# Two-layer cross-attention, self-attention and mixture-of-experts forward pass on one NeuronCore

A Trainium2 kernel in raw Bass, and a series of changes to it. Each change is traced through the code, then its result is given.

The kernel runs six stages over 512 token rows, with hand-written programs for the sync, PE, ACT, Pool and DVE engines that meet only through semaphores. In `l1_xattn` each of 8 batches attends to 1601 keys, cut into 13 tiles and four chunks of 4, 3, 3 and 3 tiles. PE projects keys into banks 0 and 1, DVE copies them to `k1f`, ACT squares them and takes the inverse root mean square into `r1`, and the normalised keys are split into a high and a low fp16 part in the two buffers of `k1s`. PE then forms scores in banks 4 to 7, ACT exponentiates them into `p1`, and PE accumulates the weighted values in bank 3. In its loop the semaphores between the compute engines count once or twice per chunk, tile or batch, and the waits on them compute their thresholds from the batch, chunk and tile indices.

## The inputs

The reference program's inputs, by name, type and shape:

~~~text
x: float32 [8, 64, 256]
ctx_2048: float32 [8, 1601, 256]
mask_BxS2_bk0: bool [8, 1601]
L0_xattn_norm_w: float32 [256]
L0_xattn_wq: float32 [256, 256]
L0_xattn_wk: float32 [256, 256]
L0_xattn_wv: float32 [256, 256]
L0_xattn_wo: float32 [256, 256]
L0_xattn_wg: float32 [256, 256]
L0_attn_W_K: float32 [16, 128, 256]
L0_attn_W_Q: float32 [16, 128, 256]
L0_attn_W_V: float32 [16, 128, 256]
L0_attn_W_O: float32 [256, 2048]
L0_ffn_gate_weight: float32 [32, 256]
L0_ffn_gate_up_proj: float32 [32, 192, 256]
L0_ffn_down_proj: float32 [32, 256, 96]
L0_ffn_merge_groups: int32 [32]
L0_ffn_dominant_experts: int32 [8]
L1_xattn_Wq: float32 [256, 256]
L1_xattn_Wk: float32 [256, 256]
L1_xattn_Wv: float32 [256, 256]
L1_attn_w_attn: float32 [256, 288]
L1_attn_w_out: float32 [256, 256]
L1_ffn_Wr: float32 [16, 256]
L1_ffn_bias: float32 [16]
L1_ffn_Wg: float32 [16, 256, 128]
L1_ffn_Wu: float32 [16, 256, 128]
L1_ffn_Wd: float32 [16, 128, 256]
L1_ffn_sWg: float32 [256, 128]
L1_ffn_sWu: float32 [256, 128]
L1_ffn_sWd: float32 [128, 256]
~~~

## The kernel

This version passes the check below. Parts that the changes do not touch are left out, as marked.

~~~python
from contextlib import ExitStack
import concourse.bass as bass
import numpy as np
from concourse import mybir
ALU = mybir.AluOpType
ACT = mybir.ActivationFunctionType
AX = mybir.AxisListType
F32 = mybir.dt.float32
U8 = mybir.dt.uint8
BF16 = mybir.dt.bfloat16
F16 = mybir.dt.float16
I32 = mybir.dt.int32
P = 128
B, S, D = 8, 64, 256
T = B * S
TT = T // P
DC = D // P
S2 = 1601
KT = -(-S2 // P)
S2P = KT * P
NT = B * KT
H0, HD0 = 16, 16
G0 = H0 // 2
HA, HDA = 16, 128
# ... lines 25 to 27 left out
HB, HDB = 16, 16
QKV = (HB + 2) * HDB
E1, I1 = 16, 128
NX = E1 + 1
NCH = 4
CHUNK = [KT * j // NCH + (KT * j % NCH > 0) for j in range(NCH + 1)]
NEG = -1e30
LN_EPS, RMS_EPS = 1e-5, 1e-6
def constants():
# ... lines 37 to 45 left out
    parts = {
# ... lines 47 to 59 left out
        "count": np.arange(NT + 1)[None, :] * np.ones((P, 1)),
        "tile": np.concatenate([p, p // KT], 1),
        "group": np.ones((P, 1)) * np.arange(G)[None, :],
    }
# ... lines 64 to 70 left out
CONST, CONST_AT = constants()
class Chain:
    def __init__(self, eng, sem):
        self.eng, self.sem, self.n, self.loops = eng, sem, 0, []
    def value(self):
        v = self.n
        for var, per in self.loops:
            v = v + var * per
        return v
    def __call__(self, ins):
        ins.then_inc(self.sem, 1)
        self.n += 1
        self.eng.wait_ge(self.sem, self.value())
    def enter(self, var, per):
        self.loops.append((var, per))
        return self.n
    def leave(self, began, count):
        _, per = self.loops.pop()
        assert self.n - began == per, (self.n - began, per)
        self.n = began + per * count
def build(nc, a, out, stages=(1, 2, 3, 4, 5, 6)):
    with ExitStack() as ctx:
        def sb(name, shape, dt=F32):
            return ctx.enter_context(nc.sbuf_tensor(name, shape, dt))
        def sem(name):
            return ctx.enter_context(nc.semaphore(name))
        pair = [ctx.enter_context(nc.psum_tensor(f"banks{2 * i}", [P, 1024], F32)) for i in range(4)]
        bank = [pair[i // 2][:, i % 2 * 512:(i % 2 + 1) * 512] for i in range(8)]
        cst = sb("cst", [P, CONST.shape[1]])
        def const(name):
            lo, hi = CONST_AT[name]
            return cst[:, lo:hi]
# ... lines 103 to 133 left out
        ctx_tile = sb("ctx_tile", [P, DC, P])
        mask_tiles = sb("mask_tiles", [B * KT, P], U8)
        mask_tile = sb("mask_tile", [1, P], U8)
        tile_any = sb("tile_any", [P, 1])
# ... lines 138 to 216 left out
        q1bd = [sb(f"q1bd{k}", [P, DC, 2, 8, S], F16) for k in range(2)]
        k1s = [sb(f"k1s{k}", [P, DC, 2, 4 * P], F16) for k in range(2)]
        k1f = paT[:].rearrange("p u t k -> p u (t k)")
        sq1, r1 = kaT, qaT
        p1 = wa
# ... lines 222 to 238 left out
        r1_ready = sem("r1_ready")
        k1_normed = sem("k1_normed")
        k1_high = sem("k1_high")
        k1_ready = sem("k1_ready")
        v1_projected = sem("v1_projected")
# ... lines 244 to 249 left out
        o1_folded = sem("o1_folded")
        o1T_ready = sem("o1T_ready")
        o1_turned = sem("o1_turned")
        r1_ln = sem("r1_ln")
        v1_copied = sem("v1_copied")
        q1bd_low = sem("q1bd_low")
        wqkv = sb("wqkv", [P, DC, QKV])
        wout = sb("wout", [P, DC, D])
        NR = HB + 1
# ... lines 259 to 283 left out
        NB = 4
# ... lines 285 to 318 left out
        COUNT_AT = 2 * (NT + 1)
        LN_AT = {st: k for k, st in enumerate(stages)}
        N1 = G if 3 in stages else 0
        R1 = 1 if 3 in stages else 0
        block = ctx.enter_context(nc.Block())
        xd = a["x"].rearrange("b s d -> (b s) d").rearrange("(t p) d -> p t d", p=P)
        od = out.rearrange("b s d -> (b s) d").rearrange("(t p) d -> p t d", p=P)
        @block.sync
        def _(sp):
# ... lines 328 to 332 left out
            def l0_xattn():
                def load(i):
                    n = sp.value_load(plan[0:1, bass.ds(i, 1)], min_val=0, max_val=NT - 1)
                    sp.dma_start(ctx_tile[:], a["ctxT"][bass.ds(n, 1), :, :, :].rearrange("n p c k -> p (n c) k"))\
                      .then_inc(ctx_loaded, 16)
                    sp.dma_start(mask_tile[:], a["mask"][bass.ds(n, 1), :]).then_inc(mask_tile_loaded, 16)
                sp.wait_ge(plan_ready, 1)
                n_tiles = sp.value_load(plan[0:1, COUNT_AT:COUNT_AT + 1], min_val=1, max_val=NT)
                load(0)
                with sp.Fori(0, n_tiles) as i:
                    sp.wait_ge(bias_ready, i + 1)
                    sp.wait_ge(kv_projected, i + 1)
                    load(i + 1)
            def l0_attn():
                def load(n, k):
                    sp.dma_start(wa[k][:], a["wa"][bass.ds(n, 1), :, :].rearrange("n p f -> p (n f)")).then_inc(wa_loaded[k], 16)
# ... lines 349 to 361 left out
                def load(n, k):
                    e = sp.value_load(dom[0:1, bass.ds(n, 1)], min_val=0, max_val=E0 - 1)
                    load_expert(a["gu0"], a["dn0"], I0, e, k)
# ... lines 365 to 371 left out
            def l1_xattn():
                sp.dma_start(w1[:], a["w1"]).then_inc(w1_loaded, 16)
                def load(first, n, k):
                    sp.dma_start(ctxc[k][:, 0:n, :, :].rearrange("p t c k -> p t (c k)"),
                                 a["ctxT"][bass.ds(first, n), :, :, :].rearrange("t p c k -> p t (c k)")).then_inc(ctxc_loaded[k], 16)
                for j in range(2):
                    load(CHUNK[j], CHUNK[j + 1] - CHUNK[j], j)
                with sp.Fori(0, B) as b:
                    for j in range(NCH):
                        jj = (j + 2) % NCH
                        bb = b if j + 2 < NCH else (b + 1) % B
                        sp.wait_ge(v1_projected, b * KT + CHUNK[j + 1])
                        load(bb * KT + CHUNK[jj], CHUNK[jj + 1] - CHUNK[jj], j % 2)
            def l1_attn():
                sp.dma_start(wqkv[:], a["wqkv"]).then_inc(wb_loaded, 16)
                sp.dma_start(wout[:], a["wout"]).then_inc(wb_loaded, 16)
# ... lines 388 to 424 left out
        def _(pe):
# ... lines 426 to 434 left out
            def l0_xattn():
# ... lines 436 to 459 left out
                def project(i):
# ... lines 461 to 468 left out
                    mm.then_inc(kv_projected, 1)
                def scores(i):
                    pe.wait_ge(q0bd_ready, i + 1)
                    pe.wait_ge(bias_ready, i + 1)
                    pe.wait_ge(k0_ready, i + 1)
                    for m in range(DC):
                        pe.matmul(bank[2 + m], ones_row[:], tile_bias[:].rearrange("p g k -> p (g k)"),
                                  start=True, stop=False, skip_group_check=True)
                        for g in range(4):
                            mm = pe.matmul(bank[2 + m][:, g * P:(g + 1) * P],
                                           q0bd[:, m, 2 * g:2 * g + 2, :].rearrange("p h q -> p (h q)"),
                                           k0T[:, m, :], start=False, stop=True, skip_group_check=True)
                    mm.then_inc(scored, 1)
                project(0)
                scores(0)
                with pe.Fori(0, n_tiles) as i:
                    pe.wait_ge(v0_ready, i + 1)
# ... lines 486 to 489 left out
                    mm.then_inc(turned, 1)
                    scores(i + 1)
                    pe.wait_ge(pT_act, i + 1)
                    pe.wait_ge(pT_dve, i + 1)
# ... lines 494 to 601 left out
            def l1_ffn():
                pe.wait_ge(router_loaded, 80)
                router(1, wr1, E1)
                pe.wait_ge(we_ready, R1 + 1)
                experts(N1, N1 // NB, E1, I1, True)
            def l1_xattn():
                pe.wait_ge(w1_loaded, 16)
                for m in range(DC):
                    for c in range(DC):
                        mm = pe.matmul(bank[2 + m], w1[:, 0, c, m * P:(m + 1) * P], xnT[:, c, :],
                                       start=(c == 0), stop=(c == DC - 1))
                mm.then_inc(q1_projected, 1)
                pe.wait_ge(q1_squared, 1)
                for m in range(DC):
                    mm = pe.matmul(bank[4 + m], const("mean8"), sq1[:, m, :], start=True, stop=True)
                mm.then_inc(q1_meaned, 1)
                pe.wait_ge(q1_r, 1)
                def project_keys(b, j):
                    k, w = j % 2, CHUNK[j + 1] - CHUNK[j]
                    pe.wait_ge(ctxc_loaded[k], 16 * (b * (NCH // 2) + j // 2 + 1))
                    for m in range(DC):
                        for c in range(DC):
                            mm = pe.matmul(bank[m][:, 0:w * P], w1[:, 1, c, m * P:(m + 1) * P], ctxc[k][:, 0:w, c, :],
                                           start=(c == 0), stop=(c == DC - 1))
                    mm.then_inc(k1_projected, 1)
                def mean_squares(b, j):
                    w = CHUNK[j + 1] - CHUNK[j]
                    pe.wait_ge(k1_squared, b * NCH + j + 1)
                    if j == 1:
                        pe.wait_ge(o1T_ready, b + 1)
                    for m in range(DC):
                        mm = pe.matmul(bank[m][:, 0:w * P], const("mean8"), sq1[:, m, 0:w * P], start=True, stop=True)
                    mm.then_inc(k1_meaned, 1)
                def project_values(b, j, t):
                    if not (isinstance(b, int) and b * KT + t == 0):
                        pe.wait_ge(v1_copied, b * KT + t)
                    for c in range(DC):
                        mm = pe.matmul(bank[2][:, 0:D], ctxc[j % 2][:, t - CHUNK[j], c, :], w1[:, 2, c, :],
                                       start=(c == 0), stop=(c == DC - 1))
                    mm.then_inc(v1_projected, 1)
                def scores(b, j, t):
                    keys, o = min(P, S2 - t * P), (t - CHUNK[j]) * P
                    if t == CHUNK[j]:
                        pe.wait_ge(k1_ready, b * NCH + j + 1)
                    if t == 0:
                        pe.wait_ge(q1bd_ready, b + 1)
                        pe.wait_ge(q1bd_low, b + 1)
                    for m in range(DC):
                        if not (isinstance(b, int) and b * KT + t == 0):
                            pe.wait_ge(p1_ready, b * 2 * KT + 2 * t + m - 1)
                        for h in range(2):
                            for part in range(2):
                                mm = pe.matmul(bank[4 + 2 * m + h][0:keys, :], k1s[j % 2][:, m, h, o:o + keys],
                                               q1bd[part][:, m, h, :, :].rearrange("p h q -> p (h q)"),
                                               start=(part == 0), stop=(part == 1))
                        mm.then_inc(s1_scored, 1)
                def mix(b, j, t):
                    keys = min(P, S2 - t * P)
                    pe.wait_ge(v1_copied, b * KT + t + 1)
                    pe.wait_ge(p1_ready, b * 2 * KT + 2 * t + 2)
                    if t == 0:
                        pe.wait_ge(acc1_copied, b + 1)
                    for g in range(G1):
                        q, s = g % 4, g // 4
                        mm = pe.matmul(bank[3][32 * q:32 * q + 32, s * P:(s + 1) * P], v1[0:keys, j % 2, t - CHUNK[j], g, :],
                                       p1[t % 2][0:keys, g * P:(g + 1) * P], start=(t == 0 and s == 0), stop=(t == KT - 1),
                                       skip_group_check=True)
                    mm.then_inc(p1_used, 1)
                project_keys(0, 0)
                mean_squares(0, 0)
                for t in range(CHUNK[1]):
                    project_values(0, 0, t)
                project_keys(0, 1)
                scores(0, 0, 0)
                with pe.Fori(0, B) as b:
                    for j in range(NCH):
                        b1, j1 = (b, j + 1) if j + 1 < NCH else (b + 1, 0)
                        b2, j2 = (b, j + 2) if j + 2 < NCH else (b + 1, j + 2 - NCH)
                        values = list(range(CHUNK[j1], CHUNK[j1 + 1]))
                        for t in range(CHUNK[j], CHUNK[j + 1]):
                            if t == CHUNK[j]:
                                mean_squares(b1, j1)
                            elif t + 1 == CHUNK[j + 1]:
                                project_keys(b2, j2)
                            if t + 1 < KT:
                                scores(b, j if t + 1 < CHUNK[j + 1] else j + 1, t + 1)
                            for _ in range(2 if t == CHUNK[j] + 1 else 1):
                                if values:
                                    project_values(b1, j1, values.pop(0))
                            mix(b, j, t)
                        assert not values
                    scores(b + 1, 0, 0)
                    pe.wait_ge(acc1_copied, b + 2)
                    pe.wait_ge(k1_copied, (b + 1) * NCH + 2)
                    for s in range(4):
                        mm = pe.transpose(bank[0][:, s * P:(s + 1) * P], acc1[:, s * P:(s + 1) * P], ident)
                    mm.then_inc(acc1_turned, 1)
                    pe.wait_ge(on1_ready, b + 1)
                    for c in range(DC):
                        mm = pe.matmul(bank[1][:, c * S:(c + 1) * S],
                                       on1[:, 8 * c:8 * c + 8, :].rearrange("p g j -> p (g j)"), const("fold"),
                                       start=True, stop=True)
                    mm.then_inc(o1_folded, 1)
                pe.wait_ge(o1T_ready, B + 1)
                pe.wait_ge(v1_copied, B * KT + CHUNK[1])
                for c in range(DC):
                    for i in range(TT):
                        mm = pe.transpose(bank[i][:, c * P:(c + 1) * P], o1T[:, c, i * P:(i + 1) * P], ident)
                mm.then_inc(o1_turned, 1)
            def l1_attn():
                pe.wait_ge(wb_loaded, 32)
                for t in range(TT):
                    for c in range(DC):
                        mm = pe.matmul(bank[2 + t][:, 0:QKV], xnT[:, c, t * P:(t + 1) * P], wqkv[:, c, :],
                                       start=(c == 0), stop=(c == DC - 1))
                    mm.then_inc(qkv_projected, 1)
                def turn_qk(t):
# ... lines 719 to 725 left out
                    pe.transpose(bank[0][:, 2 * P:3 * P], krep[:, t, :, :].rearrange("p h d -> p (h d)"), ident)\
                      .then_inc(qk_turned, 1)
                def scores(j):
                    t, m, h = j // 4, j // 2 % 2, j % 2
                    if j % 4 == 0:
                        pe.wait_ge(qbT_ready, t + 1)
                        pe.wait_ge(kbd_ready, t + 1)
                    if j >= 2:
                        pe.wait_ge(b_maxed, j - 1)
                    pe.matmul(bank[6 + j % 2], qbT[:, m, t * P:(t + 1) * P],
                              kbd[t % 2][:, 4 * h:4 * h + 4, :].rearrange("p h k -> p (h k)"), start=True, stop=True)\
                      .then_inc(b_scored, 1)
                def mix(j):
                    t = j // 4
                    pe.wait_ge(b_normed, j + 1)
                    if j >= 1:
                        pe.wait_ge(pbT_ready, j)
                    for h in range(4):
                        mm = pe.transpose(bank[1][:, h * P:(h + 1) * P], pa[:, j % 2, h, :], ident)
                    mm.then_inc(b_turned, 1)
                    pe.wait_ge(pbT_ready, j + 1)
                    if j >= 4 and j % 4 == 0:
                        pe.wait_ge(ob_ready, t)
                    for h in range(4):
                        k = (j % 4 * 4 + h) * HDB
                        mm = pe.matmul(bank[2][:, k:k + HDB], paT[:, j % 2, h, :], vb[:, t, :], start=True, stop=True)
                    mm.then_inc(b_mixed, 1)
# ... lines 753 to 766 left out
                for j in range(4 * TT + 1):
                    if j < 4 * TT:
                        scores(j)
                    if j % 4 == 1 and j // 4 + 1 < TT:
                        turn_qk(j // 4 + 1)
                    if j >= 1:
                        mix(j - 1)
                    if j >= 4 and j % 4 == 0:
                        project(j // 4 - 1)
# ... lines 776 to 795 left out
        def _(act):
            chain = Chain(act, act_chain)
            def rsqrt(dst, src, bias, scale=1.0):
                chain(act.activation(lnv[:], src, ACT.Ln, bias=bias, scale=scale))
                return act.activation(dst, lnv[:], ACT.Exp, scale=-0.5)
            def layernorm(stage):
# ... lines 802 to 808 left out
                if stage == 1:
                    act.wait_ge(w0_loaded, 32)
                    act.activation(xnT[:, 0, :], bank[0], ACT.Copy, scale=normw[:, 0:1]).then_inc(xnT_act, 1)
                else:
                    act.activation(xnT[:, 0, :], bank[0], ACT.Copy).then_inc(xnT_act, 1)
            def l0_xattn():
                act.wait_ge(q0_projected, 1)
                for m in range(DC):
                    act.activation(q0T[:, m, :], bank[2 + m], ACT.Copy, scale=HD0 ** -0.5).then_inc(q0T_ready, 1)
                act.wait_ge(gate_projected, 1)
                for i in range(TT):
                    e = act.activation(gate[:, i, :], bank[4 + i][:, 0:D], ACT.Exp, scale=-1.0)
                e.then_inc(gate_exp, 1)
                act.wait_ge(plan_ready, 1)
                n_tiles = act.value_load(plan[0:1, COUNT_AT:COUNT_AT + 1], min_val=1, max_val=NT)
                def copy_k(i):
                    act.wait_ge(kv_projected, i + 1)
                    act.activation(k0T[:].rearrange("p m k -> p (m k)"), bank[0][:, 0:D], ACT.Copy).then_inc(k0_ready, 1)
                copy_k(0)
                with act.Fori(0, n_tiles) as i:
                    act.wait_ge(shifted, i + 1)
                    act.activation(probs0[:], probs0[:], ACT.Exp).then_inc(exped, 1)
                    act.activation(alpha[:], m_step[:], ACT.Exp).then_inc(alpha_ready, 1)
                    copy_k(i + 1)
                    act.wait_ge(turned, i + 1)
                    act.activation(probs0T[:, 0:4, :].rearrange("p g k -> p (g k)"), bank[4], ACT.Copy).then_inc(pT_act, 1)
                act.wait_ge(o_folded, 1)
                act.activation(o0T[:, 0, :], bank[0], ACT.Copy).then_inc(o0T_ready, 1)
            def l0_attn():
                with act.Fori(0, HA // 4) as i:
                    for k in range(2):
                        n = i * 2 + k
                        for u in range(2):
                            act.wait_ge(kqa_projected, 2 * n + u + 1)
                            act.activation(kaT[:, u, :], bank[3 * u], ACT.Copy)
                            act.activation(qaT[:, u, :], bank[3 * u + 1], ACT.Copy).then_inc(kqa_ready, 1)
                        for u in range(2):
                            act.wait_ge(a_maxed, 2 * n + u + 1)
# ... lines 847 to 850 left out
                        for u in range(2):
                            act.wait_ge(a_turned, 2 * n + u + 1)
                            act.activation(paT[:, u, :, :].rearrange("p t q -> p (t q)"), bank[3 * u], ACT.Copy).then_inc(paT_ready, 1)
            def router(r):
                act.wait_ge(r_shifted, r * R1 + 1)
                ne = (E0, E1)[r]
                act.activation(pr[:, :, 0:ne], pr[:, :, 0:ne], ACT.Exp).then_inc(r_exped, 1)
            def experts(n0, count, width, one_more):
                def silu(k, n):
                    act.wait_ge(e_projected, n + 1)
                    act.activation(hid[k][0:width, :], bank[2 * (k % 2)][0:width, :], ACT.Silu).then_inc(silu_ready, 1)
                with act.Fori(0, count // NB) as i:
                    for k in range(NB):
                        silu(k, n0 + i * NB + k)
                if one_more:
                    silu(0, n0 + count)
            def l1_xattn():
                def mean_rsqrt(first, w, n):
                    for m in range(DC):
                        act.activation(r1[:, m, 0:w], bank[first + m][:, 0:w], ACT.Ln, bias=eps[:, 1:2]).then_inc(r1_ln, 1)
                    act.wait_ge(r1_ln, n)
                    return act.activation(r1[:, :, 0:w], r1[:, :, 0:w], ACT.Exp, scale=-0.5)
                act.wait_ge(q1_projected, 1)
                for m in range(DC):
                    e = act.activation(sq1[:, m, :], bank[2 + m], ACT.Square)
                e.then_inc(q1_squared, 1)
                act.wait_ge(q1_meaned, 1)
                mean_rsqrt(4, 512, 2).then_inc(q1_r, 1)
                def square(b, j):
                    w = (CHUNK[j + 1] - CHUNK[j]) * P
                    act.wait_ge(k1_copied, b * NCH + j + 1)
                    act.activation(sq1[:, :, 0:w], k1f[:, :, 0:w], ACT.Square).then_inc(k1_squared, 1)
                def norm(b, j):
                    act.wait_ge(k1_meaned, b * NCH + j + 1)
                    mean_rsqrt(0, (CHUNK[j + 1] - CHUNK[j]) * P, 2 * (b * NCH + j) + 4).then_inc(r1_ready, 1)
                def high_k(b, j):
                    w = (CHUNK[j + 1] - CHUNK[j]) * P
                    act.wait_ge(k1_normed, b * NCH + j + 1)
                    for half in range(2):
                        own = slice(S * half, S * half + S)
                        act.activation(k1s[j % 2][own, :, half, 0:w], k1f[own, :, 0:w], ACT.Copy).then_inc(k1_high, 1)
                def exp(b, t):
                    keys = min(P, S2 - t * P)
                    act.wait_ge(p1_used, b * KT + max(t, 1))
                    for m in range(DC):
                        act.wait_ge(s1_scored, b * 2 * KT + 2 * t + m + 1)
                        act.activation(p1[t % 2][0:keys, m * 1024:(m + 1) * 1024], pair[2 + m][0:keys, :], ACT.Exp,
                                       scale=HD1 ** -0.5).then_inc(p1_ready, 1)
                square(0, 0)
                norm(0, 0)
                high_k(0, 0)
                square(0, 1)
                exp(0, 0)
                with act.Fori(0, B) as b:
                    for j in range(NCH):
                        b1, j1 = (b, j + 1) if j + 1 < NCH else (b + 1, 0)
                        b2, j2 = (b, j + 2) if j + 2 < NCH else (b + 1, j + 2 - NCH)
                        for t in range(CHUNK[j], CHUNK[j + 1]):
                            if t == CHUNK[j]:
                                norm(b1, j1)
                            if t + 1 < KT:
                                exp(b, t + 1)
                            if t == CHUNK[j]:
                                high_k(b1, j1)
                        square(b2, j2)
                    exp(b + 1, 0)
            def l1_attn():
                for j in range(4 * TT + 1):
                    if j < 4 * TT:
                        t = j // 4
                        if j % 4 == 0:
                            act.wait_ge(qk_turned, t + 1)
                            act.activation(qbT[:, :, t * P:(t + 1) * P], bank[0][:, 0:D].rearrange("p (m q) -> p m q", m=DC), ACT.Copy)\
                               .then_inc(qbT_ready, 1)
                        act.wait_ge(b_maxed, j + 1)
                        for h in range(4):
                            e = act.activation(pa[:, j % 2, h, :], pa[:, j % 2, h, :], ACT.Exp, bias=maxa[:, j % 2, h:h + 1],
                                               scale=HDB ** -0.5, accum_out=suma[:, j % 2, h:h + 1])
                        e.then_inc(b_exped, 1)
                    if j >= 1:
                        act.wait_ge(b_turned, j)
                        act.activation(paT[:, (j - 1) % 2, :, :].rearrange("p t q -> p (t q)"), bank[1], ACT.Copy).then_inc(pbT_ready, 1)
            act.sem_inc(p1_used, 1)
            act.preload_act_table_set("natural_log_exp_and_others")
            act.wait_ge(eps_ready, 2)
            if 1 in stages:
                layernorm(1)
                l0_xattn()
            if 2 in stages:
# ... lines 940 to 956 left out
        def _(pool):
            def l0_xattn():
                pool.wait_ge(consts_loaded, 16)
                pool.wait_ge(q0T_ready, 2)
                pool.wait_ge(plan_ready, 1)
                n_tiles = pool.value_load(plan[0:1, COUNT_AT:COUNT_AT + 1], min_val=1, max_val=NT)
                def queries(i):
                    b = pool.value_load(plan[0:1, bass.ds(i + NT + 1, 1)], min_val=0, max_val=B - 1)
                    for m in range(DC):
                        ins = pool.tensor_tensor(q0bd[:, m, :, :], const("head16").unsqueeze(2).broadcast_to([P, 8, S]),
                                                 q0T[:, m, bass.ds(b * S, S)].unsqueeze(1).broadcast_to([P, 8, S]), ALU.mult)
                    ins.then_inc(q0bd_ready, 1)
                queries(0)
                with pool.Fori(0, n_tiles) as i:
                    pool.wait_ge(scored, i + 1)
                    queries(i + 1)
            def l1_xattn():
                pool.wait_ge(consts_loaded, 16)
                pool.wait_ge(q1_split, 1)
                def queries(bb):
                    for m in range(DC):
                        for h in range(2):
                            ins = pool.tensor_tensor(q1bd[1][:, m, h, :, :], const("head8s").unsqueeze(2).broadcast_to([P, 8, S]),
                                                     q1s[1][:, m, h, bass.ds(bb * S, S)].unsqueeze(1).broadcast_to([P, 8, S]), ALU.mult)
                    ins.then_inc(q1bd_low, 1)
                queries(0)
                with pool.Fori(0, B) as b:
                    pool.wait_ge(s1_scored, (b + 1) * 2 * KT)
                    queries((b + 1) % B)
            if 1 in stages:
                l0_xattn()
            if 4 in stages:
                l1_xattn()
        @block.vector
        def _(v):
            chain = Chain(v, dve_chain)
            def layernorm(stage):
                s = LN_AT[stage]
                for i in range(TT):
                    ins = v.bn_stats(stats[:, i, :], x[:, i, :])
                chain(ins)
                for i in range(TT):
                    ins = v.bn_aggr(mv[:, i, :], stats[:, i, :])
                ins.then_inc(var_ready, 1)
                v.wait_ge(var_ready, s + 1)
                v.wait_ge(rstd_ready, s + 1)
                if stage == 1:
                    for i in range(TT):
                        chain(v.tensor_scalar(xn[:, i, :], x[:, i, :], mv[:, i, 0:1], rstd[:, i:i + 1],
                                              ALU.subtract, ALU.mult))
                    for i in range(TT):
                        ins = v.tensor_tensor_reduce(scratch[:, i, :], xn[:, i, :], xn[:, i, :], 1.0, 0.0,
                                                     ALU.mult, ALU.add, ms[:, i:i + 1])
                    ins.then_inc(sumsq_ready, 1)
                    v.wait_ge(rrms_ready, 1)
# ... lines 1012 to 1015 left out
                    v.tensor_scalar(xnT[:, 1, :], bank[1], normw[:, 1:2], None, ALU.mult).then_inc(xnT_dve, 1)
                else:
                    for i in range(TT):
                        v.tensor_scalar(xn[:, i, :], x[:, i, :], mv[:, i, 0:1], rstd[:, i:i + 1],
# ... lines 1020 to 1022 left out
            def l0_xattn():
                v.memset(ones_row[:], 1.0).then_inc(ones_ready, 1)
                v.wait_ge(mask_loaded, 16)
                v.tensor_reduce(tile_any[0:B * KT, :], mask_tiles[:], AX.X, ALU.max).then_inc(any_ready, 1)
                v.wait_ge(any_turned, 1)
                v.tensor_copy(tile_at[0:NT, :], bank[0][0:NT, 0:1]).then_inc(tile_at_ready, 1)
# ... lines 1029 to 1044 left out
                def batch_of(i):
                    return v.value_load(plan[0:1, bass.ds(i + NT + 1, 1)], min_val=0, max_val=B - 1)
                def mask_bias(i):
                    v.wait_ge(mask_tile_loaded, 16 * (i + 1))
                    v.tensor_scalar(tile_bias[:], mask_tile[:].unsqueeze(1).broadcast_to([1, 4, P]),
                                    1.0, -NEG, ALU.subtract, ALU.mult).then_inc(bias_ready, 1)
                def copy_v(i):
                    v.wait_ge(kv_projected, i + 1)
                    v.tensor_copy(v0[:, :, 0:2 * HD0], bank[1][:, 0:D].rearrange("p (g j) -> p g j", g=G0)).then_inc(v0_ready, 1)
# ... lines 1054 to 1071 left out
                with v.Fori(0, n_tiles) as i:
                    PER_TILE = 5
# ... lines 1074 to 1102 left out
            def l0_attn():
                PER_PAIR = 4
# ... lines 1105 to 1134 left out
            def l1_xattn():
# ... lines 1136 to 1142 left out
                chain(v.tensor_tensor(q1T[:], q1T[:], r1[:], ALU.mult))
                for half in range(2):
                    own = slice(S * half, S * half + S)
                    for to in range(2):
                        ins = v.tensor_copy(q1s[0][S * to:S * to + S, :, half, :], q1T[own, :, :])
                    chain(ins)
                    for to in range(2):
                        ins = v.tensor_tensor(q1s[1][S * to:S * to + S, :, half, :], q1T[own, :, :],
                                              q1s[0][own, :, half, :], ALU.subtract)
                ins.then_inc(q1_split, 1)
                v.wait_ge(q1_split, 1)
                def queries(bb):
                    for m in range(DC):
                        for h in range(2):
                            ins = v.tensor_tensor(q1bd[0][:, m, h, :, :], const("head8s").unsqueeze(2).broadcast_to([P, 8, S]),
                                                  q1s[0][:, m, h, bass.ds(bb * S, S)].unsqueeze(1).broadcast_to([P, 8, S]), ALU.mult)
                    ins.then_inc(q1bd_ready, 1)
                def copy_k(b, j):
                    w = (CHUNK[j + 1] - CHUNK[j]) * P
                    v.wait_ge(k1_projected, b * NCH + j + 1)
                    v.tensor_copy(k1f[:, :, 0:w], pair[0][:].rearrange("p (m k) -> p m k", m=DC)[:, :, 0:w]).then_inc(k1_copied, 1)
                def norm_k(b, j):
                    w = (CHUNK[j + 1] - CHUNK[j]) * P
                    v.wait_ge(k1_copied, b * NCH + j + 1)
                    v.wait_ge(r1_ready, b * NCH + j + 1)
                    v.tensor_tensor(k1f[:, :, 0:w], k1f[:, :, 0:w], r1[:, :, 0:w], ALU.mult).then_inc(k1_normed, 1)
                    v.wait_ge(k1_normed, b * NCH + j + 1)
                def low_k(b, j):
                    w = (CHUNK[j + 1] - CHUNK[j]) * P
                    k = k1s[j % 2]
                    for half in range(2):
                        v.wait_ge(k1_high, 2 * (b * NCH + j) + half + 1)
                        own, other = slice(S * half, S * half + S), slice(S - S * half, P - S * half)
                        ins = v.tensor_tensor(k[other, :, half, 0:w], k1f[own, :, 0:w], k[own, :, half, 0:w], ALU.subtract)
                    ins.then_inc(k1_ready, 1)
                def copy_v(b, j, t):
                    v.wait_ge(v1_projected, b * KT + t + 1)
                    v.tensor_copy(v1[:, j % 2, t - CHUNK[j], :, 0:2 * HD1], bank[2][:, 0:D].rearrange("p (g j) -> p g j", g=G1))\
                     .then_inc(v1_copied, 1)
                copy_k(0, 0)
                queries(0)
                norm_k(0, 0)
                low_k(0, 0)
                for t in range(CHUNK[1]):
                    copy_v(0, 0, t)
                copy_k(0, 1)
                PER_BATCH = 2
                with v.Fori(0, B) as b:
                    began = chain.enter(b, PER_BATCH)
                    for j in range(NCH):
                        b1, j1 = (b, j + 1) if j + 1 < NCH else (b + 1, 0)
                        b2, j2 = (b, j + 2) if j + 2 < NCH else (b + 1, j + 2 - NCH)
                        norm_k(b1, j1)
                        values = list(range(CHUNK[j1], CHUNK[j1 + 1]))
                        copy_v(b1, j1, values[0])
                        low_k(b1, j1)
                        for t in values[1:3]:
                            copy_v(b1, j1, t)
                        if j == NCH - 1:
                            v.wait_ge(s1_scored, (b + 1) * 2 * KT)
                            queries((b + 1) % B)
                        for t in values[3:]:
                            copy_v(b1, j1, t)
                        copy_k(b2, j2)
                        if j == NCH - 1:
                            v.wait_ge(p1_used, (b + 1) * KT + 1)
                            v.tensor_copy(acc1, bank[3]).then_inc(acc1_copied, 1)
                    v.wait_ge(acc1_turned, b + 1)
                    o = bank[0].rearrange("p (g r) -> p g r", g=G1)
                    chain(v.reciprocal(rden1[:], o[:, :, 2 * HD1]))
                    chain(v.tensor_tensor(on1[:], o[:, :, 0:2 * HD1], rden1[:].unsqueeze(2).broadcast_to([P, G1, 2 * HD1]), ALU.mult))
                    v.tensor_tensor(on1[:], on1[:], const("own8").unsqueeze(1).broadcast_to([P, G1, 2 * HD1]), ALU.mult)\
                     .then_inc(on1_ready, 1)
                    v.wait_ge(o1_folded, b + 1)
                    v.tensor_copy(o1T[:, :, bass.ds(b * S, S)], bank[1][:, 0:DC * S].rearrange("p (c q) -> p c q", c=DC))\
                     .then_inc(o1T_ready, 1)
                    chain.leave(began, B)
                v.wait_ge(o1_turned, 1)
                for i in range(TT):
                    ins = v.tensor_tensor(x[:, i, :], x[:, i, :], bank[i][:, 0:D], ALU.add)
                chain(ins)
            def l1_attn():
                for t in range(TT):
                    v.wait_ge(qkv_projected, t + 1)
                    z = bank[2 + t][:, 0:NR * HDB].rearrange("p (h d) -> p h d", h=NR)
                    hd = HDB // 2
                    cos, sin = const("cos"), const("sin")
                    v.tensor_tensor(rot[:, t, :, :], z, cos.unsqueeze(1).broadcast_to([P, NR, HDB]), ALU.mult)
                    v.tensor_tensor(rot2[:, t, :, 0:hd], z[:, :, hd:], sin[:, 0:hd].unsqueeze(1).broadcast_to([P, NR, hd]), ALU.mult)
                    v.tensor_tensor(rot2[:, t, :, hd:], z[:, :, 0:hd], sin[:, hd:].unsqueeze(1).broadcast_to([P, NR, hd]), ALU.mult)
                    chain(v.tensor_copy(vb[:, t, :], bank[2 + t][:, NR * HDB:QKV]))
                    chain(v.tensor_tensor(rot[:, t, :, :], rot[:, t, :, :], rot2[:, t, :, :], ALU.add))
                    v.tensor_copy(krep[:, t, :, :], rot[:, t, HB:NR, :].broadcast_to([P, 8, HDB])).then_inc(rotated, 1)
                for j in range(4 * TT + 1):
                    t = j // 4
                    if j < 4 * TT:
                        if j % 4 == 0:
                            v.wait_ge(qk_turned, t + 1)
                            v.wait_ge(qbT_ready, t + 1)
                            v.tensor_tensor(kbd[t % 2][:], const("head16").unsqueeze(2).broadcast_to([P, 8, P]),
                                            bank[0][:, 2 * P:3 * P].unsqueeze(1).broadcast_to([P, 8, P]), ALU.mult).then_inc(kbd_ready, 1)
                        v.wait_ge(b_scored, j + 1)
                        if j >= 2:
                            v.wait_ge(b_turned, j - 1)
                        chain(v.tensor_tensor(pa[:, j % 2, :, :], bank[6 + j % 2].rearrange("p (h k) -> p h k", h=4),
                                              const("block").unsqueeze(1).broadcast_to([P, 4, P]), ALU.add))
                        chain(v.tensor_reduce(maxa[:, j % 2, :], pa[:, j % 2, :, :], AX.X, ALU.max))
                        v.tensor_scalar(maxa[:, j % 2, :], maxa[:, j % 2, :], -HDB ** -0.5, None, ALU.mult).then_inc(b_maxed, 1)
                        v.wait_ge(b_exped, j + 1)
                        v.reciprocal(suma[:, j % 2, :], suma[:, j % 2, :]).then_inc(b_summed, 1)
                        v.wait_ge(b_summed, j + 1)
                        v.tensor_tensor(pa[:, j % 2, :, :], pa[:, j % 2, :, :],
                                        suma[:, j % 2, :].unsqueeze(2).broadcast_to([P, 4, P]), ALU.mult).then_inc(b_normed, 1)
                    if j >= 4 and j % 4 == 0:
                        t = j // 4 - 1
                        v.wait_ge(b_mixed, j)
                        v.tensor_copy(ob[:, t, :], bank[2][:, 0:D]).then_inc(ob_ready, 1)
                        v.wait_ge(ob_turned, t + 1)
                        v.tensor_copy(obT[:, :, t * P:(t + 1) * P], bank[3][:, 0:D].rearrange("p (c q) -> p c q", c=DC)).then_inc(obT_ready, 1)
                        v.wait_ge(b_out, t + 1)
                        v.tensor_tensor(x[:, t, :], x[:, t, :], bank[4][:, 0:D], ALU.add).then_inc(b_added, 1)
                v.wait_ge(b_added, TT)
# ... lines 1265 to 1311 left out
            def experts(n0, count, width, one_more):
                def hidden(k, n):
                    v.wait_ge(silu_ready, n + 1)
                    v.tensor_tensor(hid[k][0:width, :], hid[k][0:width, :], bank[2 * (k % 2) + 1][0:width, :], ALU.mult)\
                     .then_inc(hid_ready, 1)
# ... lines 1317 to 1330 left out
                if one_more:
                    hidden(0, n0 + count)
                    add(0, n0 + count, count)
            for free in (a_added, e_added, o1T_ready, acc1_copied):
                v.sem_inc(free, 1)
            v.memset(eps[:, 0:1], LN_EPS).then_inc(eps_ready, 1)
# ... lines 1337 to 1362 left out
def layout(inputs):
    f = {k: np.asarray(v) for k, v in inputs.items()}
    def wide(w):
        return w.reshape(DC, P, -1).transpose(1, 0, 2)
# ... lines 1367 to 1371 left out
    r = {
# ... lines 1373 to 1393 left out
        "bias1": f["L1_ffn_bias"].reshape(1, E1),
        "mask": mask.reshape(B * KT, P),
        "ctxT": ctxT.reshape(B, DC, P, KT, P).transpose(0, 3, 2, 1, 4).reshape(B * KT, P, DC, P),
    }
    return {k: np.ascontiguousarray(v) for k, v in r.items()}
def kernel(**inputs):
# ... lines 1400 to 1403 left out
    aps = {k: nc.dram_tensor(f"in_{k}", v.shape, mybir.dt.from_np(v.dtype), kind="ExternalInput").ap()
           for k, v in arrays.items()}
    out = nc.dram_tensor("out_x", (B, S, D), F32, kind="ExternalOutput").ap()
# ... lines 1407 to 1410 left out
~~~

## The check

Each version is built for the chip and then run in the instruction-level simulator with its race detector on. The run must end, and the outputs must be finite and agree with the reference within bounds. A version can fail by a data race (a PSUM bank conflict among them), a semaphore race, a deadlock, NaN or inf, wrong values, a read of memory that it has not written, or a refusal by the build. The simulator fills memory that was never written with NaN and refuses most reads of bytes that still belong to an earlier tile.

## Change 1, to the kernel above

~~~diff
--- before.py
+++ after.py
@@ -679,16 +679,17 @@
                         b2, j2 = (b, j + 2) if j + 2 < NCH else (b + 1, j + 2 - NCH)
                         values = list(range(CHUNK[j1], CHUNK[j1 + 1]))
                         for t in range(CHUNK[j], CHUNK[j + 1]):
+                            if t + 1 < KT:
+                                scores(b, j if t + 1 < CHUNK[j + 1] else j + 1, t + 1)
                             if t == CHUNK[j]:
                                 mean_squares(b1, j1)
-                            elif t + 1 == CHUNK[j + 1]:
+                            elif values:
+                                project_values(b1, j1, values.pop(0))
+                            mix(b, j, t)
+                            if t + 1 == CHUNK[j + 1]:
                                 project_keys(b2, j2)
-                            if t + 1 < KT:
-                                scores(b, j if t + 1 < CHUNK[j + 1] else j + 1, t + 1)
-                            for _ in range(2 if t == CHUNK[j] + 1 else 1):
-                                if values:
-                                    project_values(b1, j1, values.pop(0))
-                            mix(b, j, t)
+                            elif values:
+                                project_values(b1, j1, values.pop(0))
                         assert not values
                     scores(b + 1, 0, 0)
                     pe.wait_ge(acc1_copied, b + 2)
@@ -883,12 +884,6 @@
                 def norm(b, j):
                     act.wait_ge(k1_meaned, b * NCH + j + 1)
                     mean_rsqrt(0, (CHUNK[j + 1] - CHUNK[j]) * P, 2 * (b * NCH + j) + 4).then_inc(r1_ready, 1)
-                def high_k(b, j):
-                    w = (CHUNK[j + 1] - CHUNK[j]) * P
-                    act.wait_ge(k1_normed, b * NCH + j + 1)
-                    for half in range(2):
-                        own = slice(S * half, S * half + S)
-                        act.activation(k1s[j % 2][own, :, half, 0:w], k1f[own, :, 0:w], ACT.Copy).then_inc(k1_high, 1)
                 def exp(b, t):
                     keys = min(P, S2 - t * P)
                     act.wait_ge(p1_used, b * KT + max(t, 1))
@@ -898,7 +893,6 @@
                                        scale=HD1 ** -0.5).then_inc(p1_ready, 1)
                 square(0, 0)
                 norm(0, 0)
-                high_k(0, 0)
                 square(0, 1)
                 exp(0, 0)
                 with act.Fori(0, B) as b:
@@ -906,12 +900,10 @@
                         b1, j1 = (b, j + 1) if j + 1 < NCH else (b + 1, 0)
                         b2, j2 = (b, j + 2) if j + 2 < NCH else (b + 1, j + 2 - NCH)
                         for t in range(CHUNK[j], CHUNK[j + 1]):
-                            if t == CHUNK[j]:
-                                norm(b1, j1)
                             if t + 1 < KT:
                                 exp(b, t + 1)
                             if t == CHUNK[j]:
-                                high_k(b1, j1)
+                                norm(b1, j1)
                         square(b2, j2)
                     exp(b + 1, 0)
             def l1_attn():
@@ -979,8 +971,20 @@
                             ins = pool.tensor_tensor(q1bd[1][:, m, h, :, :], const("head8s").unsqueeze(2).broadcast_to([P, 8, S]),
                                                      q1s[1][:, m, h, bass.ds(bb * S, S)].unsqueeze(1).broadcast_to([P, 8, S]), ALU.mult)
                     ins.then_inc(q1bd_low, 1)
+                def high_k(b, j):
+                    w = (CHUNK[j + 1] - CHUNK[j]) * P
+                    n = 2 * (b * NCH + j)
+                    pool.wait_ge(k1_normed, b * NCH + j + 1)
+                    pool.tensor_copy(k1s[j % 2][0:S, :, 0, 0:w], k1f[0:S, :, 0:w]).then_inc(k1_high, 1)
+                    pool.wait_ge(k1_high, n + 1)
+                    pool.tensor_copy(k1s[j % 2][S:P, :, 1, 0:w], k1f[S:P, :, 0:w]).then_inc(k1_high, 1)
+                    pool.wait_ge(k1_high, n + 2)
                 queries(0)
+                pool.wait_ge(q1bd_low, 1)
+                high_k(0, 0)
                 with pool.Fori(0, B) as b:
+                    for j in range(NCH):
+                        high_k(*((b, j + 1) if j + 1 < NCH else (b + 1, 0)))
                     pool.wait_ge(s1_scored, (b + 1) * 2 * KT)
                     queries((b + 1) % B)
             if 1 in stages:
@@ -1203,10 +1207,10 @@
                             queries((b + 1) % B)
                         for t in values[3:]:
                             copy_v(b1, j1, t)
-                        copy_k(b2, j2)
                         if j == NCH - 1:
                             v.wait_ge(p1_used, (b + 1) * KT + 1)
                             v.tensor_copy(acc1, bank[3]).then_inc(acc1_copied, 1)
+                        copy_k(b2, j2)
                     v.wait_ge(acc1_turned, b + 1)
                     o = bank[0].rearrange("p (g r) -> p g r", g=G1)
                     chain(v.reciprocal(rden1[:], o[:, :, 2 * HD1]))
~~~

This reorders the PE loop around scores, mean_squares, project_keys and project_values, moves high_k from ACT to Pool, runs ACT's norm after exp, and puts DVE's copy_k after the acc1 copy. Two things are to be checked: whether Pool's high_k writes k1s only after the scores reading that buffer finish, and whether project_keys overwrites bank[0] and bank[1] only after norm has read them.

`CHUNK` starts at tiles 0, 4, 7 and 10, and `k1s` has two buffers, so `high_k(b1, j1)` overwrites what the scores of chunk j - 1 read. Pool first waits for `k1_normed`, which DVE raises after `r1_ready`, which ACT's `norm(b1, j1)` raises. That norm follows `exp(b, t + 1)` at `t == CHUNK[j]`, whose `s1_scored` waits cover the second tile of chunk j. The Trainium skill ("TensorE: Matmul & The Clock Gate") says matmuls complete in program order, so all scores of chunk j - 1 are finished.

`project_keys(b2, j2)` writes banks 0 and 1, which `norm(b1, j1)` reads. It follows `mix` of the chunk's last tile, which waits for both `p1_ready` increments of that tile. Every chunk has at least three tiles, so ACT issues that `exp` behind the norm, and `act.wait_ge(r1_ln, n)` inside the norm holds ACT until both bank reads are done.

`mix` of tile 12 precedes `project_keys` on PE, so the `p1_used` wait ahead of `copy_k` closes no circle. Both places hold.

Verdict: it passes the check.

Result: the version passed the check.

## Change 2, to the kernel above

~~~diff
--- before.py
+++ after.py
@@ -911,7 +911,7 @@
                             if t + 1 < KT:
                                 exp(b, t + 1)
                             if t == CHUNK[j]:
-                                high_k(b1, j1)
+                                norm(b1, j1)
                         square(b2, j2)
                     exp(b + 1, 0)
             def l1_attn():
~~~

In ACT's chunk loop of l1_xattn, this replaces the call high_k(b1, j1) that follows exp with a call norm(b1, j1). Two things are to be checked: whether r1_ready and r1_ln rise by the amounts per chunk that their waits assume, and whether k1_high receives every increment that low_k waits for, with k1s filled for each chunk.

Each `norm` adds two to `r1_ln` and one to `r1_ready`. With c = b * NCH + j, `mean_rsqrt` waits for `r1_ln` at 2c + 4 and `norm_k` for `r1_ready` at c + 1, which allows one norm per chunk. ACT now calls `norm(b1, j1)` twice at `t == CHUNK[j]`, around `exp`.

At b = 0, j = 0 the first `norm(0, 1)` ends with an Exp that writes `r1[:, :, 0:384]` in place. `exp(0, 1)` waits only for `p1_used` and `s1_scored`, and the second norm waits for `k1_meaned` at 2, already passed. None of these waits depends on that Exp finishing. The second norm's first Ln therefore writes `r1[:, 0, 0:384]` over a write not known to be complete: a data race.

`k1_high` is a second fault. Only `high_k(0, 0)` remains, giving 2, while `low_k(0, 1)` waits for 3, so DVE would stall there and `k1s[1]` is never filled. ACT reaches its second Ln using scores of chunk 0 alone, so the race is met first.

Verdict: it fails with a data race.

Result: the version failed with a data race.

~~~text
RaceCondition: Single-core race (core 0)
WRITE(qaT) without proper synchronization with prior op WRITE(qaT) which is Activation instruction #260, but this WRITE is only synchronized with Activation instructions through #259.
Prior Instruction I-2105 : ACT Activation wait:S[r1_ln]>=R[Activation_tmp_2102] out=[dt.float32@qaT_set:[[1024, 128], [512, 2], [1, 384]]] in=[dt.float32@qaT_set:[[1024, 128], [512, 2], [1, 384]], 0, -0.5, 0] func=ActivationFunctionType.Exp  update:S[r1_ready]++1
Current Instruction I-2124 : ACT Activation wait:S[k1_meaned]>=R[Activation_tmp_2093] out=[dt.float32@qaT_set:[[1024, 128], [1, 384]]] in=[dt.float32@banks0_set:[[1024, 128], [1, 384]], dt.float32@eps_set+1:[[2, 128], [1, 1]], 1, 0] func=ActivationFunctionType.Ln  update:S[r1_ln]++1
~~~

## Change 3, to the kernel above

~~~diff
--- before.py
+++ after.py
@@ -1207,6 +1207,7 @@
                         if j == NCH - 1:
                             v.wait_ge(p1_used, (b + 1) * KT + 1)
                             v.tensor_copy(acc1, bank[3]).then_inc(acc1_copied, 1)
+                        copy_k(b2, j2)
                     v.wait_ge(acc1_turned, b + 1)
                     o = bank[0].rearrange("p (g r) -> p g r", g=G1)
                     chain(v.reciprocal(rden1[:], o[:, :, 2 * HD1]))
~~~

This adds a copy_k(b2, j2) call in DVE's chunk loop, after the conditional copy of bank[3] into acc1. Two things are to be checked: whether each value of k1_copied that square and the PE transposes await stands for the chunk they mean, and whether every write of k1f by copy_k is ordered against the ACT reads of k1f in square.

The prologue's two calls bring `k1_copied` to 2. `square(b, j)` waits for b * 4 + j + 1 and the transposes for (b + 1) * 4 + 2, so each chunk may add one. The loop now holds `copy_k(b2, j2)` twice and adds two. After b = 0, j = 0 the count is 4, which `square(0, 3)` takes as its own chunk although only (0, 2) is copied.

`square(0, 2)` waits for 3, which the first copy raises, so the second copy's write of `k1f` has no order against that read. An earlier pair is already unordered. At j = 0 the body under `if j == NCH - 1:` is skipped, both copies wait for `k1_projected` at 3, and DVE waits for nothing between them. The Trainium skill ("VectorE: DVE Perf Modes") calls the gap between DVE instructions no data-visibility fence.

The second copy writes the same 384 columns per half of `k1f` before the first is known complete. `square(0, 2)` can read only after the first copy completes, and `square(0, 3)` comes later still, so this data race is met first.

Verdict: it fails with a data race.

Result: the version failed with a data race.

~~~text
RaceCondition: Single-core race (core 0)
WRITE(paT) without proper synchronization with prior op WRITE(paT) which is DVE instruction #619, but this WRITE is only synchronized with DVE instructions through #617.
Prior Instruction I-3244 : DVE TensorCopy wait:S[k1_projected]>=R[DVE_tmp_3241] out=[dt.float32@paT_set:[[1024, 128], [512, 2], [1, 384]]] in=[dt.float32@banks0_set:[[1024, 128], [512, 2], [1, 384]]]  update:S[k1_copied]++1
Current Instruction I-3246 : DVE TensorCopy wait:S[k1_projected]>=R[DVE_tmp_3241] out=[dt.float32@paT_set:[[1024, 128], [512, 2], [1, 384]]] in=[dt.float32@banks0_set:[[1024, 128], [512, 2], [1, 384]]]  update:S[k1_copied]++1
~~~

## Change 4, on top of change 1

~~~diff
--- before.py
+++ after.py
@@ -900,6 +900,8 @@
                         b1, j1 = (b, j + 1) if j + 1 < NCH else (b + 1, 0)
                         b2, j2 = (b, j + 2) if j + 2 < NCH else (b + 1, j + 2 - NCH)
                         for t in range(CHUNK[j], CHUNK[j + 1]):
+                            if t == CHUNK[j]:
+                                norm(b1, j1)
                             if t + 1 < KT:
                                 exp(b, t + 1)
                             if t == CHUNK[j]:
@@ -987,6 +989,7 @@
                         high_k(*((b, j + 1) if j + 1 < NCH else (b + 1, 0)))
                     pool.wait_ge(s1_scored, (b + 1) * 2 * KT)
                     queries((b + 1) % B)
+                    pool.wait_ge(q1bd_low, b + 2)
             if 1 in stages:
                 l0_xattn()
             if 4 in stages:
~~~

This adds a norm(b1, j1) call ahead of exp at the first tile of each chunk in ACT's loop, and a Pool wait on q1bd_low after the queries call in its loop. Two things are to be checked: whether q1bd_low can reach b + 2 at that wait, and whether r1_ready and r1_ln advance per chunk as norm_k and mean_rsqrt count them.

`queries(0)` leaves `q1bd_low` at 1, and the loop's call in iteration b adds one, giving b + 2. The new Pool wait follows that call, and nothing the call needs stands behind the wait, so Pool passes it.

`mean_rsqrt` counts two `r1_ln` increments per chunk, and `norm_k` one `r1_ready`. ACT now calls `norm(b1, j1)` before and after `exp` at `t == CHUNK[j]`. At b = 0, j = 0 the first call's Exp writes `r1[:, :, 0:384]` and raises `r1_ready` to 2. Next, `exp(0, 1)` waits for `p1_used` at 1 and `s1_scored` at 3 and 4, and the second call waits for `k1_meaned` at 2, already reached. No wait here proves that Exp complete, so the second call's first Ln writes `r1[:, 0, 0:384]` unordered against it: a data race.

The counts are a second fault. The second call waits for `r1_ln` at 6, reached before its own two Ln, and lifts `r1_ready` to 3, which `norm_k(0, 2)` awaits. Both are used only after that Ln has issued, so the overwrite is met first.

Verdict: it fails with a data race.

Result: the version failed with a data race.

~~~text
RaceCondition: Single-core race (core 0)
WRITE(qaT) without proper synchronization with prior op WRITE(qaT) which is Activation instruction #258, but this WRITE is only synchronized with Activation instructions through #257.
Prior Instruction I-2102 : ACT Activation wait:S[r1_ln]>=R[Activation_tmp_2099] out=[dt.float32@qaT_set:[[1024, 128], [512, 2], [1, 384]]] in=[dt.float32@qaT_set:[[1024, 128], [512, 2], [1, 384]], 0, -0.5, 0] func=ActivationFunctionType.Exp  update:S[r1_ready]++1
Current Instruction I-2121 : ACT Activation wait:S[k1_meaned]>=R[Activation_tmp_2090] out=[dt.float32@qaT_set:[[1024, 128], [1, 384]]] in=[dt.float32@banks0_set:[[1024, 128], [1, 384]], dt.float32@eps_set+1:[[2, 128], [1, 1]], 1, 0] func=ActivationFunctionType.Ln  update:S[r1_ln]++1
~~~
